# A change to a kernel

A Trainium2 kernel in raw Bass. Each change is traced through the code before it is run; then its result is given, and at the end why.

## The inputs

The reference program's inputs, by name, type and shape:

~~~text
x: float32 [4, 512, 256]
ctx_1024: float32 [4, 1601, 256]
L0_attn_qkv_w: float32 [256, 768]
L0_attn_qkv_b: float32 [768]
L0_attn_out_w: float32 [256, 256]
L0_attn_out_b: float32 [256]
L0_attn_g_attn: float32 [256]
L0_attn_b_attn: float32 [256]
L0_attn_g1: float32 [256]
L0_attn_b1: float32 [256]
L0_attn_g2: float32 [256]
L0_attn_b2: float32 [256]
L0_attn_w_ctx: float32 [256, 256]
L0_attn_w_x: float32 [256, 256]
L0_attn_b_inl: float32 [256]
L0_attn_ff_w1: float32 [256, 1024]
L0_attn_ff_b1: float32 [1024]
L0_attn_ff_w2: float32 [1024, 256]
L0_attn_ff_b2: float32 [256]
L0_xattn_Wq: float32 [256, 512]
L0_xattn_Wk: float32 [256, 512]
L0_xattn_Wv: float32 [256, 512]
L0_xattn_Wo: float32 [512, 256]
L0_xattn_bo: float32 [256]
L0_ffn_packed_weight: int32 [16384]
L0_ffn_weight_scale: float32 [1]
L0_ffn_bias: float32 [256]
L1_attn_W_dq: float32 [256, 64]
L1_attn_W_uq: float32 [64, 256]
L1_attn_W_dkv: float32 [256, 64]
L1_attn_W_uk: float32 [64, 256]
L1_attn_W_uv: float32 [64, 256]
L1_attn_W_o: float32 [256, 256]
L1_xattn_Uq: float32 [256, 128]
L1_xattn_Vq: float32 [256, 128]
L1_xattn_bq: float32 [256]
L1_xattn_Uk: float32 [256, 128]
L1_xattn_Vk: float32 [256, 128]
L1_xattn_bk: float32 [256]
L1_xattn_Uv: float32 [256, 128]
L1_xattn_Vv: float32 [256, 128]
L1_xattn_bv: float32 [256]
L1_xattn_Uo: float32 [256, 128]
L1_xattn_Vo: float32 [256, 128]
L1_xattn_bo: float32 [256]
L1_ffn_Wg: float32 [256, 6]
L1_ffn_bg: float32 [6]
L1_ffn_W1: float32 [6, 256, 512]
L1_ffn_b1: float32 [6, 512]
L1_ffn_W2: float32 [6, 512, 256]
L1_ffn_b2: float32 [6, 256]
L2_attn_log_A_real: float32 [64]
L2_attn_A_imag: float32 [64]
L2_attn_B: float32 [64, 256]
L2_attn_C: float32 [256, 64, 2]
L2_attn_D: float32 [256]
L2_attn_log_step: float32 [1]
L2_xattn_W: float32 [256, 512]
L2_xattn_b: float32 [256]
L2_ffn_base_W: float32 [256, 256]
L2_ffn_base_b: float32 [256]
L2_ffn_disc_mu: float32 [8, 256]
L2_ffn_disc_sigma: float32 [8, 256]
L2_ffn_down_W: float32 [8, 256, 64]
L2_ffn_down_b: float32 [8, 64]
L2_ffn_up_W: float32 [8, 64, 256]
L2_ffn_up_b: float32 [8, 256]
L2_ffn_conv_W: float32 [8, 256, 256]
L2_ffn_conv_b: float32 [8, 256]
L3_attn_qkv_w: float32 [256, 768]
L3_attn_qkv_b: float32 [768]
L3_attn_rq_w: float32 [256, 64]
L3_attn_rq_b: float32 [64]
L3_attn_rkv_w: float32 [256, 128]
L3_attn_rkv_b: float32 [128]
L3_attn_rout_w: float32 [64, 256]
L3_attn_rout_b: float32 [256]
L3_attn_out_w: float32 [256, 256]
L3_attn_out_b: float32 [256]
L3_attn_gl_w: float32 [16, 1]
L3_attn_gr_w: float32 [16, 1]
L3_xattn_Wq: float32 [256, 256]
L3_xattn_bq: float32 [256]
L3_xattn_Wk: float32 [256, 256]
L3_xattn_bk: float32 [256]
L3_xattn_Wv: float32 [256, 256]
L3_xattn_bv: float32 [256]
L3_xattn_Wo: float32 [256, 256]
L3_xattn_bo: float32 [256]
L3_ffn_w1: float32 [256, 1024]
L3_ffn_b1: float32 [1024]
L3_ffn_w2: float32 [1024, 256]
L3_ffn_b2: float32 [256]
~~~

## The kernel

This version passes the check below. Parts that the changes do not touch are left out, as marked.

~~~python
from contextlib import ExitStack, contextmanager
from dataclasses import dataclass, replace
import concourse.bass as bass
from concourse import mybir
F32 = mybir.dt.float32
BF16 = mybir.dt.bfloat16
I32 = mybir.dt.int32
ALU = mybir.AluOpType
ACT = mybir.ActivationFunctionType
AX = mybir.AxisListType
P = 128
B, S, D = 4, 512, 256
M = 1601
TT = S // P
DT = D // P
MT = (M + P - 1) // P
# ... lines 17 to 26 left out
def stage(nc, *signals):
    with ExitStack() as held:
        last, used[:] = used[:], []
        turn = 1 - last[0][0] if last else 0
        sems = [held.enter_context(nc.semaphore(f"{s}_{turn}")) for s in signals]
        with nc.Block() as block:
# ... lines 33 to 37 left out
            yield (block, *sems)
        for _turn, _old, old_held in last:
            old_held.close()
        used.append((turn, sems, held.pop_all()))
# ... lines 42 to 60 left out
    def step(instruction):
        done[0] += 1
        instruction.then_inc(sem, 1)
        engine.wait_ge(sem, done[0])
# ... lines 65 to 74 left out
        sb = lambda name, shape: ctx.enter_context(nc.sbuf_tensor(name, shape, F32))
        self.psum = ctx.enter_context(nc.psum_tensor("psum", [P, BANKS * BANK], F32))
# ... lines 77 to 80 left out
        self.ident = sb("ident", [P, P])
        self.ones = sb("ones", [P, BANK])
# ... lines 83 to 94 left out
    def bank(self, j):
        return self.psum[:, (j % BANKS) * BANK:(j % BANKS + 1) * BANK]
# ... lines 97 to 99 left out
def constants_stage(core, x):
    nc = core.nc
    with ExitStack() as held:
        causal = held.enter_context(nc.sbuf_tensor(core.named("causal"), [P, 2, P], F32))
        with stage(nc, "filled", "x_loaded") as (block, filled, x_loaded):
            @block.gpsimd
            def _(pool):
                pool.memset(core.ident[:], 0.0).then_inc(filled, 1)
                pool.memset(causal[:], 0.0).then_inc(filled, 1)
                pool.memset(core.ones[:], 1.0).then_inc(filled, 1)
# ... lines 110 to 115 left out
                pool.tensor_copy(core.ident16[:], core.ident[:]).then_inc(filled, 1)
# ... lines 117 to 124 left out
def load_stage(core, loads, zeroed=(), ones=()):
    nc = core.nc
    with stage(nc, "padding_zeroed", "loaded_by_sp", "loaded_by_act") as (block, padding_zeroed, by_sp, by_act):
        @block.gpsimd
        def _(pool):
            for z in zeroed:
                pool.memset(z, 0.0).then_inc(padding_zeroed, 1)
            if ones:
                pool.wait_ge(padding_zeroed, len(zeroed))
# ... lines 134 to 136 left out
        def _(sp):
            if zeroed or ones:
                sp.wait_ge(padding_zeroed, len(zeroed) + len(ones))
# ... lines 140 to 144 left out
        def _(act):
            if zeroed or ones:
                act.wait_ge(padding_zeroed, len(zeroed) + len(ones))
# ... lines 148 to 159 left out
def take_turned_stage(core, b):
    nc = core.nc
    with stage(nc, "taken_by_dve", "taken_by_act", "turned_ready", "copied_by_dve", "copied_by_act") as (
            block, taken_by_dve, taken_by_act, turned_ready, copied_by_dve, copied_by_act):
        half = TT // 2
        rows = lambda cut: core.x_all[:, bass.ds(b, 1), cut].rearrange("p o t d -> p (o t) d")
        @block.vector
        def _(dve):
            nc.vector.tensor_copy(core.x[:, 0:half], rows(slice(0, half))).then_inc(taken_by_dve, 1)
# ... lines 169 to 172 left out
        def _(act):
            nc.scalar.copy(core.x[:, half:TT], rows(slice(half, TT))).then_inc(taken_by_act, 1)
            act.wait_ge(turned_ready, 2)
            nc.scalar.copy(core.xT[:, 1], core.bank(1)).then_inc(copied_by_act, 1)
# ... lines 177 to 215 left out
def norm_stage(core, source, out, add=None, total=None):
    nc = core.nc
    with stage(nc, "added", "stats_ready", "moments_ready", "variance_ready", "root_ready", "rstd_ready", "normed") as (
            block, added, stats_ready, moments_ready, variance_ready, root_ready, rstd_ready, normed):
        @block.vector
        def _(dve):
            v = nc.vector
            y = source
            if add is not None:
                y = total
                for t in range(TT):
                    v.tensor_tensor(total[:, t], source[:, t], add[:, t], ALU.add).then_inc(added, 1)
# ... lines 228 to 235 left out
            v.tensor_scalar(core.spread[:], core.moments[:, :, 1], EPS, None, ALU.add).then_inc(variance_ready, 1)
            dve.wait_ge(root_ready, 2)
            v.reciprocal(core.rstd[:], core.root[:]).then_inc(rstd_ready, 1)
# ... lines 239 to 244 left out
        def _(act):
            nc.scalar.activation(core.root[:], core.ones[:, 0:TT], ACT.Sqrt).then_inc(root_ready, 1)
# ... lines 247 to 249 left out
def residual_norm(core, b, delta=None):
    delta = core.delta if delta is None else delta
    norm_stage(core, core.x[:], lambda t: core.x_all[:, bass.ds(b, 1), t].rearrange("p o d -> p (o d)"), add=delta[:], total=delta[:])
def out_of_bank(core, engine, to, scale=None, bias=None, func=None):
    nc = core.nc
    rows, cols = to.shape[0], to.shape[-1]
    def evacuate(bank):
        held = bank[0:rows, 0:cols]
# ... lines 258 to 270 left out
        last = nc.tensor.matmul(out, lhsT, rhs, start=(i == 0), stop=(i == len(terms) - 1))
    return last
def turned(core, source, to, rows=S, scale=None, bias=None, features=DT):
# ... lines 274 to 289 left out
def turned_back(core, source, evacuations, features=DT):
# ... lines 291 to 293 left out
        def multiply(bank, t=t):
# ... lines 295 to 299 left out
def columns_out(core, weight, xT, to, n, m=P, bias=None, func=None, engines=("act", "dve")):
# ... lines 301 to 313 left out
def rows_out(core, xT, weight, n, cols, evacuation, bias_row=None):
# ... lines 315 to 318 left out
        def multiply(bank, t=t, r=r):
# ... lines 320 to 327 left out
        engine = ("act", "dve")[t % 2]
        return engine, out_of_bank(core, engine, to[0:r, t])
    return evacuation
def added_to(core, other, to):
    def evacuation(t, r=P):
        return "dve", lambda bank: core.nc.vector.tensor_tensor(to[0:r, t], bank[0:r, 0:to.shape[2]], other[0:r, t], ALU.add)
# ... lines 334 to 336 left out
def rowed(v):
    return v.rearrange("(a n) -> a n", a=1)
# ... lines 339 to 346 left out
class Heads:
# ... lines 348 to 353 left out
    dh: int
    keys: int
    scale: float
    blocks: object
# ... lines 358 to 360 left out
def parts_stage(core, jobs):
# ... lines 362 to 364 left out
    with stage(nc, "high_ready", "rest_ready", "middle_ready", "low_ready", "parts_stored") as (
            block, high_ready, rest_ready, middle_ready, low_ready, parts_stored):
        @block.scalar
        def _(act):
            for i in range(len(pieces) + 1):
                if i < len(pieces):
                    x, parts, r, t = pieces[i]
                    nc.scalar.copy(parts[0:r, HIGH, t], x[0:r, t]).then_inc(high_ready, 1)
                if i >= 1:
                    x, parts, r, t = pieces[i - 1]
                    act.wait_ge(rest_ready, i)
                    nc.scalar.copy(parts[0:r, MIDDLE, t], x[0:r, t]).then_inc(middle_ready, 1)
# ... lines 377 to 396 left out
    return core.nc.dram_tensor(core.named(name), (PARTS, rows, n), BF16, kind="Internal").ap()
# ... lines 398 to 400 left out
def stacked_loads(engine, a, g, to, parts_of, side, semaphores):
    heads_of = parts_of.rearrange("c (h d) n -> c h d n", d=a.dh)
    for (h0, h1), loaded in zip(load_batches(a.at_once), semaphores):
        for term, rows in enumerate(STACKS[a.dh]):
            for r, parts in enumerate(rows):
                of = heads_of[parts[side], bass.ds(g * a.at_once + h0, h1 - h0)].rearrange("h d n -> d h n")
                engine.dma_start(to[r * a.dh:(r + 1) * a.dh, term, h0:h1], of).then_inc(loaded, 16)
# ... lines 408 to 414 stand in the diff
    here = bass.ds(g * a.at_once, a.at_once)
    if full:
        pool.tensor_copy(vg[:, 0:full], a.v[:, 0:full, here]).then_inc(copied, 1)
    if full < KT:
        r = kt_rows(a.keys, KT - 1)
        pool.tensor_copy(vg[0:r, full], a.v[0:r, full, here]).then_inc(copied, 1)
def value_pieces(a):
# ... lines 422 to 424 left out
def attention_stage(core, a, g, bufs):
    nc = core.nc
    HB, dh = a.at_once, a.dh
    TERMS = STACKS[dh]
    KT = (a.keys + P - 1) // P
    slot = value_slot(dh)
    side_by_side = slot == 32
    stacked = len(TERMS[0]) * dh
# ... lines 433 to 438 stand in the diff
    for q in range(TT):
        bl = a.blocks(q)
        k0, k1 = bl[0][0] * P, min(a.keys, (bl[-1][0] + 1) * P)
        for i, c in enumerate(range(k0, k1, CHUNK)):
            head_chunks.append((q, i, c, min(CHUNK, k1 - c), [(kt, m) for kt, m, _ in bl if m is not None and c <= kt * P < c + CHUNK]))
            chunks_of_tile = max(chunks_of_tile, i + 1)
    CH = len(head_chunks)
    blocks = []
    for kt in range(KT):
        seen = [q for q in range(TT) if any(b[0] == kt for b in a.blocks(q))]
        masks = [(q, next(b[2] for b in a.blocks(q) if b[0] == kt)) for q in seen]
        blocks.append((kt, kt_rows(a.keys, kt), seen[0], len(seen), [(q, m) for q, m in masks if m is not None]))
    BL = len(blocks)
    first_block = [min(i for i, bl in enumerate(blocks) if bl[2] <= q < bl[2] + bl[3]) for q in range(TT)]
    last_block = [max(i for i, bl in enumerate(blocks) if bl[2] <= q < bl[2] + bl[3]) for q in range(TT)]
    order = sorted([(h + (i + 0.5) / CH, 0, h, i) for h in range(HB) for i in range(CH)] +
                   [(h + a.lag + (i + 0.5) / BL, 1, h, i) for h in range(HB) for i in range(BL)])
    plan = []
    turned, behind, outputs = 0, [], []
    for _, stream, h, i in order:
        if stream == 0:
            plan.append(("scores", h, i))
            if turned < h and i >= min(2, CH - 1):
                plan.append(("negative", turned, 0))
                turned += 1
        else:
            while turned <= h:
                plan.append(("negative", turned, 0))
                turned += 1
            plan.append(("shifted", h, i))
            if behind:
                plan.append(("values",) + behind[0])
                if outputs and behind[0][1] == 1 % BL:
                    plan.append(("output", outputs.pop(0), 0))
                if behind[0][1] == BL - 1:
                    outputs.append(behind[0][0])
            behind = [(h, i)]
    plan.append(("values",) + behind[0])
    outputs.append(behind[0][0])
    plan += [("output", h, 0) for h in outputs]
# ... lines 479 to 488 stand in the diff
            for h in range(HB):
                sp.wait_ge(parts_ready, h + 1)
                for part in range(PARTS):
                    sp.dma_start(bufs.largest_row(part, h), bufs.max_parts[:, h % 2, part]).then_inc(largest_loaded[h % 2], 16)
        @block.gpsimd
        def _(pool):
# ... lines 495 to 501 stand in the diff
                negative, parts = bufs.negative[:, h % 2], bufs.max_parts[:, h % 2]
                step(pool.tensor_copy(parts[:, HIGH], negative))
# ... lines 504 to 509 stand in the diff
                n = CH * h + i
                q, _, c, w, masks = head_chunks[i]
                if i == 0 and h in [b[0] for b in batches]:
                    pe.wait_ge(loaded[[b[0] for b in batches].index(h)], 2 * batch_loads(a))
                if n >= 2:
                    pe.wait_ge(maximum_taken, n - 1)
                base = (n % 2) * CHUNK
                for o in range(0, w, BANK):
                    m = min(BANK, w - o)
                    inside = [(kt, mask) for kt, mask in masks if c + o <= kt * P < c + o + m]
# ... lines 520 to 523 left out
                    for j, (kt, mask) in enumerate(inside):
                        at = base + kt * P - c
                        last = nc.tensor.matmul(core.psum[:, at:at + kt_rows(a.keys, kt)], core.ident16[:], mask,
                                                start=False, stop=(j == len(inside) - 1))
                last.then_inc(scores_ready, 1)
            def shifted(h, i):
                e = BL * h + i
                kt, rows, q0, nq, masks = blocks[i]
                if i == 0:
                    pe.wait_ge(largest_loaded[h % 2], 16 * PARTS * (h // 2 + 1))
                if e >= 2:
                    pe.wait_ge(exp_ready, e - 1)
                bank = core.bank(4 + e % 2)
                terms = bufs.shifted_terms(h, slice(kt * P, kt * P + rows), slice(q0 * P, (q0 + nq) * P), rows)
                for t, (lhsT, rhs) in enumerate(terms):
                    last = nc.tensor.matmul(bank[0:rows, 0:nq * P], lhsT, rhs, start=(t == 0), stop=(t == len(terms) - 1 and not masks))
# ... lines 540 to 542 left out
                last.then_inc(shifted_ready, 1)
            def values(h, i):
                e = BL * h + i
                kt, rows, q0, nq, _ = blocks[i]
                pe.wait_ge(exp_ready, e + 1)
                if e == 0 and a.at_once < a.heads:
                    pe.wait_ge(v_copied, value_pieces(a))
                if i == 0 and h >= 1:
                    pe.wait_ge(output_copied, h)
                if side_by_side:
                    for q in range(q0, q0 + nq):
                        last = nc.tensor.matmul(core.bank(6)[32 * q:32 * q + 32, 0:P], vg[0:rows, kt, h],
# ... lines 555 to 562 stand in the diff
                if what == "scores":
                    scores(h, i)
                elif what == "shifted":
                    shifted(h, i)
                elif what == "values":
                    values(h, i)
                else:
                    if last_in_bank_7:
                        pe.wait_ge(*last_in_bank_7)
                    if what == "negative":
                        pe.wait_ge(negative_ready, h + 1)
                        nc.tensor.transpose(core.bank(7)[0:TT, 0:P], bufs.largest[:, h % 2], core.ident[:]).then_inc(negative_turned, 1)
                        last_in_bank_7 = (negative_copied, h + 1)
                    else:
                        pe.wait_ge(output_copied, h + 1)
# ... lines 578 to 586 stand in the diff
        def _(act):
            stacked_loads(act, a, g, qs, a.q_parts, 1, loaded)
            for what, h, i in plan:
                if what == "shifted":
                    e = BL * h + i
                    _, rows, _, nq, _ = blocks[i]
# ... lines 593 to 598 stand in the diff
                    act.wait_ge(values_added, BL * (h + 1))
                    if h >= 1:
                        act.wait_ge(output_turned, h)
# ... lines 602 to 608 stand in the diff
            v = nc.vector
            for what, h, i in plan:
                if what == "scores":
                    n = CH * h + i
                    q, place, _, w, _ = head_chunks[i]
                    dve.wait_ge(scores_ready, n + 1)
                    base = (n % 2) * CHUNK
                    v.reduce_max(bufs.maxima[:, h % 2, q, place:place + 1], core.psum[:, base:base + w], AX.X).then_inc(maximum_taken, 1)
# ... lines 617 to 619 left out
                            dve.wait_ge(negative_turned, h - 1)
                        v.tensor_reduce(bufs.largest[:, h % 2], bufs.maxima[:, h % 2, :, 0:chunks_of_tile], AX.X, ALU.max,
                                        negate=True).then_inc(negative_ready, 1)
                elif what == "negative":
                    dve.wait_ge(negative_turned, h + 1)
                    if h >= 2:
                        dve.wait_ge(parts_ready, h - 1)
                    v.tensor_copy(bufs.negative[:, h % 2], core.bank(7)[0:TT, 0:P]).then_inc(negative_copied, 1)
# ... lines 628 to 634 stand in the diff
                                    ALU.mult).then_inc(out_kept, 1)
            if a.at_once < a.heads:
                dve.wait_ge(out_kept, HB)
                step(v.tensor_copy(a.out[:, :, bass.ds(g * (HB * dh), HB * dh)], og[:]))
@dataclass
class Buffers:
    qs: object
    ks: object
    vg: object = None
# ... lines 644 to 649 stand in the diff
    max_parts: object = None
    share: object = None
    largest_row: object = None
    shifted_terms: object = None
def attention_buffers(core, ctx, a):
    nc = core.nc
    KT = (a.keys + P - 1) // P
    HB, dh = a.at_once, a.dh
    TERMS = STACKS[dh]
    stacked = len(TERMS[0]) * dh
    sb = lambda name, shape, dt=F32: ctx.enter_context(nc.sbuf_tensor(core.named(name), shape, dt))
# ... lines 661 to 669 stand in the diff
        bufs.vg, bufs.og = a.v, a.out
    if behind:
        bufs.largest_row = lambda part, h: bufs.qs[stacked + part:stacked + part + 1, 0, h].rearrange("o (t n) -> o t n", n=P)
        bufs.shifted_terms = lambda h, keys, queries, n: [(bufs.ks[:, 0, h, keys], bufs.qs[:, 0, h, queries])]
        ones = bufs.ks[stacked:rows, 0]
    else:
        largest_rows, ones_rows = sb("largest_rows", [PARTS, HB, S], BF16), sb("ones_rows", [PARTS, P], BF16)
        bufs.largest_row = lambda part, h: largest_rows[part:part + 1, h].rearrange("o (t n) -> o t n", n=P)
        bufs.shifted_terms = lambda h, keys, queries, n: [
            *[(bufs.ks[:, t, h, keys], bufs.qs[:, t, h, queries]) for t in range(len(TERMS))],
            (ones_rows[:, 0:n], largest_rows[:, h, queries])]
        ones = ones_rows[:]
    with stage(nc, "filled") as (block, filled):
        @block.vector
        def _(dve):
            nc.vector.memset(ones, 1.0).then_inc(filled, 1)
            dve.wait_ge(filled, 1)
    return bufs
def attention(core, a, bufs=None):
# ... lines 689 to 698 left out
class TopBuffers:
    qs: object
    ks: object
    vg: object
    og: object
# ... lines 704 to 708 left out
    output: object
# ... lines 710 to 723 left out
    share: object
# ... lines 725 to 731 left out
def top_attention_stage(core, a, bufs, exact_tile=None):
    nc = core.nc
    exact = exact_tile is not None
    HB, NT = (1, 1) if exact else (a.heads, TT)
    dh, M_ = a.dh, a.keys
    (stack,) = STACKS[dh]
    stacked = len(stack) * dh
    KT = (M_ + P - 1) // P
    slot = value_slot(dh)
    OUT = slot * NT
    tiles = [(h, q) for h in range(HB) for q in range(NT)]
    N = len(tiles)
# ... lines 744 to 749 left out
    vg, og = (bufs.vg, bufs.og) if exact else (a.v, a.out)
    GROUP = 1 if exact else 2
    SLOTS = bufs.ks.shape[2] // GROUP
    query_batches = [(x, y) for x, y in ((0, GROUP), (GROUP, HB)) if y > x]
    with stage(nc, *[f"keys_{i}_loaded" for i in range(SLOTS)], "first_queries_loaded", "queries_loaded", "v_copied", "scores_ready", "scores_copied", "first_taken",
               "maximum_ready", "edge_ready", "edge_exp_ready", "low_ready", "exp_ready", "below_ready", "below_taken", "counted",
               "probs_ready", "checked", "probs_turned", "turned_copied", "values_ready", "output_copied", "output_turned", "out_kept",
               "round_step", "last_ready", "bound_ready", "dve_step") as (block, *sems):
        keys_loaded, queries_loaded = sems[:SLOTS], sems[SLOTS:SLOTS + 2]
        (v_copied, scores_ready, scores_copied, first_taken, maximum_ready, edge_ready, edge_exp_ready, low_ready, exp_ready,
         below_ready, below_taken, counted, probs_ready, checked, probs_turned, turned_copied, values_ready, output_copied,
         output_turned, out_kept, round_step, last_ready, bound_ready, dve_step) = sems[SLOTS + 2:]
        @block.sync
        def _(sp):
            keys_of = a.k_parts.rearrange("c (h d) n -> c d h n", d=dh)
            for i, h in enumerate(range(0, HB, GROUP)):
                if i >= SLOTS:
                    sp.wait_ge(scores_ready, NT * (h - (SLOTS - 1) * GROUP))
                at = (i % SLOTS) * GROUP
                here = bass.ds(exact_tile[0], 1) if exact else slice(h, h + GROUP)
                for r, parts in enumerate(stack):
                    sp.dma_start(bufs.ks[r * dh:(r + 1) * dh, 0, at:at + GROUP], keys_of[parts[0], :, here]).then_inc(keys_loaded[i % SLOTS], 16)
        @block.gpsimd
        def _(pool):
            if exact:
                full = M_ // P
                here = bass.ds(exact_tile[0], 1)
                pool.tensor_copy(vg[:, 0:full], a.v[:, 0:full, here]).then_inc(v_copied, 1)
                pool.tensor_copy(vg[0:M_ - full * P, full], a.v[0:M_ - full * P, full, here]).then_inc(v_copied, 1)
# ... lines 779 to 793 left out
        def _(pe):
            def scores(n):
# ... lines 796 to 801 left out
                if n >= 1:
                    pe.wait_ge(scores_copied if exact else exp_ready, n)
# ... lines 804 to 819 left out
            def values(n):
# ... lines 821 to 824 left out
                if q == 0 and h >= 1:
                    pe.wait_ge(output_copied, h)
# ... lines 827 to 831 left out
            def turn_output(h):
                pe.wait_ge(output_copied, h + 1)
                if h >= 1:
                    pe.wait_ge(out_kept, h)
                nc.tensor.transpose(core.bank(7)[:, 0:OUT], bufs.output[0:OUT], core.ident[0:OUT, 0:OUT]).then_inc(output_turned, 1)
# ... lines 837 to 847 left out
        def _(act):
            queries_of = a.q_parts.rearrange("c (h d) n -> c d h n", d=dh)
            for (h0, h1), loaded in zip(query_batches, queries_loaded):
                here = bass.ds(exact_tile[0], 1) if exact else slice(h0, h1)
                tokens = bass.ds(exact_tile[1] * P, P) if exact else slice(0, S)
                for r, parts in enumerate(stack):
                    act.dma_start(bufs.qs[r * dh:(r + 1) * dh, 0, h0:h1, 0:NT * P], queries_of[parts[1], :, here, tokens]).then_inc(loaded, 16)
# ... lines 855 to 870 left out
            for n in range(N + LAG + 1):
                if LAG <= n < N + LAG and (exact or n >= N):
                    copy_turned(n - LAG)
                if n < N:
                    if exact:
# ... lines 876 to 878 left out
                        nc.scalar.copy(bufs.below[:], scores_held).then_inc(scores_copied, 1)
# ... lines 880 to 883 left out
                    nc.scalar.activation(bufs.exps[:, n % 2], bufs.below[:] if exact else scores_held, ACT.Exp, scale=a.scale,
                                         bias=bufs.negmax[:, n % 2:n % 2 + 1]).then_inc(exp_ready, 1)
                    if not exact:
# ... lines 887 to 891 left out
                        act.wait_ge(exp_ready, n + 1)
# ... lines 893 to 904 left out
                if n >= LAG + 1 and (n - LAG) % NT == 0:
                    h = (n - LAG) // NT - 1
                    act.wait_ge(values_ready, NT * (h + 1))
                    if h >= 1:
                        act.wait_ge(output_turned, h)
                    nc.scalar.copy(bufs.output[0:OUT], core.bank(6)[0:OUT, 0:P]).then_inc(output_copied, 1)
        @block.vector
        def _(dve):
            step = stepper(dve, dve_step)
            v = nc.vector
            def take_maximum(n, best):
                if n >= 2:
                    dve.wait_ge(exp_ready if exact else edge_exp_ready, n - 1)
                v.tensor_scalar(bufs.negmax[:, n % 2:n % 2 + 1], best, -a.scale, None, ALU.mult).then_inc(maximum_ready, 1)
            def all_taken(n):
# ... lines 920 to 932 left out
                dve.wait_ge(exp_ready, n + 1)
# ... lines 934 to 974 left out
            def keep_output(h):
                dve.wait_ge(output_turned, h + 1)
                held = core.bank(7)[:, 0:OUT].rearrange("p (t s) -> p t s", s=slot)
                step(v.reciprocal(bufs.share[:, 0:NT], held[:, :, dh]))
                v.tensor_tensor(og[:, 0:NT, h * dh:(h + 1) * dh], held[:, :, 0:dh],
                                bufs.share[:, 0:NT].unsqueeze(2).to_broadcast([P, NT, dh]), ALU.mult).then_inc(out_kept, 1)
# ... lines 981 to 993 left out
            dve.wait_ge(out_kept, HB)
# ... lines 995 to 1003 left out
def top_flag_stage(core, bufs):
    nc = core.nc
    n = bufs.wrong.shape[1]
    with stage(nc, "summed", "flag_ready") as (block, summed, flag_ready):
        @block.tensor
        def _(pe):
            nc.tensor.matmul(core.bank(0)[0:1, 0:n], core.ones[:, 0:1], bufs.wrong[:], start=True, stop=True).then_inc(summed, 1)
        @block.vector
        def _(dve):
            dve.wait_ge(summed, 1)
            nc.vector.tensor_copy(bufs.flags[:], core.bank(0)[0:1, 0:n]).then_inc(flag_ready, 1)
            dve.wait_ge(flag_ready, 1)
def top_attention(core, a):
    nc = core.nc
    KT = (a.keys + P - 1) // P
    H, dh = a.heads, a.dh
    (stack,) = STACKS[dh]
    stacked = len(stack) * dh
    N = H * TT
    with ExitStack() as ctx:
        sb = lambda name, shape, dt=F32: ctx.enter_context(nc.sbuf_tensor(core.named(name), shape, dt))
        bufs = TopBuffers(
            qs=sb("qs", [stacked, 1, H, S], BF16), ks=sb("ks", [stacked, 1, 6, a.keys], BF16), vg=sb("vg", [P, KT, 1, value_slot(dh)]),
            og=sb("og", [P, 1, dh]), exps=sb("exps", [P, 2, a.keys]), below=sb("below", [P, a.keys]), probs=sb("probs", [P, a.keys]),
# ... lines 1028 to 1032 left out
            share=sb("share", [P, TT]), wrong=sb("wrong", [P, N + H + 1]), flags=sb("flags", [1, N + H + 1], I32))
# ... lines 1034 to 1051 left out
        engine = ("act", "dve")[t % 2]
# ... lines 1053 to 1058 left out
class Split:
    def __init__(self, core, ctx, **tiles):
        self.x, self.parts = {}, {}
        for name, (t, n) in tiles.items():
            self.x[name] = ctx.enter_context(core.nc.sbuf_tensor(core.named("whole_" + name), [P, t, n], F32))
            self.parts[name] = ctx.enter_context(core.nc.sbuf_tensor(core.named("parts_" + name), [P, PARTS, t, n], BF16))
    def store(self, core, **scratch):
        parts_stage(core, [(self.x[k], self.parts[k], scratch[k]) for k in scratch])
# ... lines 1067 to 1070 left out
def inputs_stage(core, b, ctx_in, rows, ctxT):
# ... lines 1072 to 1074 left out
    with stage(nc, *[f"context_{i}_loaded" for i in range(len(chunks))], "taken_by_dve", "taken_by_act", "turned_ready",
               "copied_by_act", "copied_by_dve") as (block, *sems):
        context_loaded = sems[:len(chunks)]
        taken_by_dve, taken_by_act, turned_ready, copied_by_act, copied_by_dve = sems[len(chunks):]
        half = TT // 2
# ... lines 1080 to 1083 left out
        def _(sp):
            here = ctx_in[bass.ds(b, 1)]
            for (t, n, r), loaded in zip(chunks, context_loaded):
                if r == P:
                    sp.dma_start(rows[:, t:t + n], here[:, t * P:(t + n) * P].rearrange("o (t p) d -> p (o t) d", p=P)).then_inc(loaded, 16)
                else:
                    assert n == 1
                    sp.dma_start(rows[0:r, t], here[:, t * P:t * P + r].rearrange("o p d -> p (o d)")).then_inc(loaded, 16)
        def copy_out(engine, first, copy, copied):
            for i, (to, n) in enumerate(banks):
                if i % 2 == first:
                    engine.wait_ge(turned_ready, i + 1)
                    copy(to, core.bank(i)[:, 0:n]).then_inc(copied, 1)
            engine.wait_ge(copied, len(banks[first::2]))
        @block.vector
        def _(dve):
            nc.vector.tensor_copy(core.x[:, 0:half], rows_of_x(slice(0, half))).then_inc(taken_by_dve, 1)
            copy_out(dve, 1, nc.vector.tensor_copy, copied_by_dve)
        @block.scalar
        def _(act):
            nc.scalar.copy(core.x[:, half:TT], rows_of_x(slice(half, TT))).then_inc(taken_by_act, 1)
# ... lines 1105 to 1125 left out
def context_load(core, ctx_in, b, rows):
    nc = core.nc
    full = M // P
    with stage(nc, "context_loaded") as (block, context_loaded):
        @block.sync
        def _(sp):
            here = ctx_in[bass.ds(b, 1)]
            sp.dma_start(rows[:, 0:full], here[:, 0:full * P].rearrange("o (t p) d -> p (o t) d", p=P)).then_inc(context_loaded, 16)
            sp.dma_start(rows[0:M - full * P, full], here[:, full * P:M].rearrange("o p d -> p (o d)")).then_inc(context_loaded, 16)
# ... lines 1135 to 1142 left out
        sb = lambda name, shape: ctx.enter_context(nc.sbuf_tensor(core.named(name), shape, F32))
# ... lines 1144 to 1161 left out
        ], zeroed=[v[:]], ones=[v[:, :, :, 16]])
# ... lines 1163 to 1201 left out
def recurrence_stage(core, w_x, drive, state, speed, rest, u, step_size, steps):
# ... lines 1203 to 1205 left out
    turns = [slice(c * W, (c + 1) * W) for _ in range(steps) for c in range(CHUNKS)]
    with stage(nc, "products_ready", "summed", "tanh_ready", "speed_ready", "state_ready", "damped", "rest_ready") as (
            block, products_ready, summed, tanh_ready, speed_ready, state_ready, damped, rest_ready):
# ... lines 1209 to 1218 left out
        def _(dve):
            v = nc.vector
            def update(i):
# ... lines 1222 to 1225 left out
                v.tensor_tensor(speed[:, :, cut], u[:, :, cut], rest[:, :, cut], ALU.add).then_inc(speed_ready, 1)
                dve.wait_ge(speed_ready, i + 1)
                v.scalar_tensor_tensor(out=state[:, :, cut], in0=speed[:, :, cut], scalar=step_size * step_size, in1=state[:, :, cut],
                                       op0=ALU.mult, op1=ALU.add).then_inc(state_ready, 1)
            for i, cut in enumerate(turns):
# ... lines 1231 to 1233 left out
                v.tensor_tensor(u[:, :, cut], core.bank(i % CHUNKS)[:, 0:DT * W].rearrange("p (f n) -> p f n", n=W),
                                drive[:, :, cut], ALU.add).then_inc(summed, 1)
            update(len(turns) - 1)
        @block.scalar
        def _(act):
            for i in range(len(turns) + 1):
                if i < len(turns):
                    cut = turns[i]
                    act.wait_ge(summed, i + 1)
# ... lines 1243 to 1249 left out
            for i, cut in enumerate(turns):
                pool.wait_ge(damped, i + 1)
                pool.wait_ge(state_ready, i + 1)
                pool.tensor_tensor(rest[:, :, cut], rest[:, :, cut], state[:, :, cut], ALU.subtract).then_inc(rest_ready, 1)
def l0_xattn(core, w, ctx_in):
    nc = core.nc
    INNER = w["L0_xattn_Wq"].shape[1]
# ... lines 1257 to 1268 stand in the diff
                ctxT = early.enter_context(nc.sbuf_tensor(core.named("ctxT"), [P, DT, M], F32))
                with ExitStack() as first:
                    inputs_stage(core, b, ctx_in, first.enter_context(nc.sbuf_tensor(core.named("ctx_rows"), [P, MT, D], F32)), ctxT)
                split = Split(core, early, q=(INNER // P, S), k=(INNER // P, M))
                product_stage(core, [
                    *columns_out(core, wq, core.xT, split.x["q"], S), *columns_out(core, wk, ctxT, split.x["k"], M),
                    *rows_out(core, ctxT, wv, M, INNER, values_into(core, v, 64))])
                split.store(core, q=q_parts, k=k_parts)
            attention(core, Heads(k_parts, q_parts, v, o, INNER // 64, 8, 64, M, 64 ** -0.5, all_blocks(M)))
            with ExitStack() as late:
                oT = late.enter_context(nc.sbuf_tensor(core.named("oT"), [P, INNER // P, S], F32))
                product_stage(core, turned(core, o, oT, features=INNER // P))
                product_stage(core, rows_out(core, oT, wo, S, D, into(core, core.delta), bias_row=bo[:]))
            residual_norm(core, b)
def l0_ffn(core, w):
    nc = core.nc
    with ExitStack() as ctx:
        sb = lambda name, shape, dt=F32: ctx.enter_context(nc.sbuf_tensor(core.named(name), shape, dt))
# ... lines 1287 to 1291 left out
        with stage(nc, "dve_step") as (block, dve_step):
            @block.vector
            def _(dve):
                step = stepper(dve, dve_step)
# ... lines 1296 to 1299 left out
        def turn(f):
            def multiply(bank):
                for s in range(4):
                    last = nc.tensor.transpose(bank[:, 64 * s:64 * s + 64], ternary[:, s, f * P:(f + 1) * P], core.ident[0:64, 0:64])
# ... lines 1304 to 1308 left out
        with loop(nc, B) as b:
            take_stage(core, b)
            with stage(nc, "dve_step") as (block, dve_step):
                @block.vector
                def _(dve):
                    step = stepper(dve, dve_step)
                    step(nc.vector.tensor_reduce(peak[:], core.x[:], AX.X, ALU.max, apply_absolute_value=True))
                    step(nc.vector.tensor_scalar(peak[:], peak[:], 1e-5, None, ALU.max))
                    step(nc.vector.reciprocal(gain[:], peak[:]))
                    step(nc.vector.tensor_scalar(gain[:], gain[:], 127.0, None, ALU.mult))
                    step(nc.vector.reciprocal(back[:], gain[:]))
                    for t in range(TT):
                        step(nc.vector.tensor_scalar(xq[:, t], core.x[:, t], gain[:, t:t + 1], None, ALU.mult))
                    step(nc.vector.tensor_scalar(xq[:], xq[:], ROUND, None, ALU.add))
# ... lines 1323 to 1327 left out
            product_stage(core, rows_out(core, core.xT, wT, S, D, lambda t, r: ("dve", lambda bank: (
                nc.vector.scalar_tensor_tensor(out=core.delta[:, t], in0=bank[:, 0:D], scalar=scale[:, 0:1], in1=bias[:],
                                               op0=ALU.mult, op1=ALU.add)))))
            residual_norm(core, b)
def l1_attn(core, w):
    nc = core.nc
    C = w["L1_attn_W_dq"].shape[1]
    with ExitStack() as ctx:
        sb = lambda name, shape: ctx.enter_context(nc.sbuf_tensor(core.named(name), shape, F32))
        w_dq, w_dkv = sb("w_dq", [P, DT, C]), sb("w_dkv", [P, DT, C])
        w_uq, w_uk, w_uv = sb("w_uq", [C, 1, D]), sb("w_uk", [C, 1, D]), sb("w_uv", [C, 1, D])
        v = sb("v", [P, TT, HEADS, value_slot(D // HEADS)])
# ... lines 1340 to 1345 left out
        ], zeroed=[v[:]], ones=[v[:, :, :, 16]])
# ... lines 1347 to 1362 left out
def l1_xattn(core, w, ctx_in):
# ... lines 1364 to 1366 left out
    with ExitStack() as ctx:
        sb = lambda name, shape: ctx.enter_context(nc.sbuf_tensor(core.named(name), shape, F32))
        up = {k: sb("up_" + k, [P, DT, R]) for k in "qkvo"}
        down = {k: sb("down_" + k, [R, 1, D]) for k in "qkvo"}
        bq, bk, bv, bo = sb("bq", [P, DT]), sb("bk", [P, DT]), sb("bv", [1, D]), sb("bo", [1, D])
# ... lines 1372 to 1408 left out
    rows, n = values.shape[1], values.shape[2]
# ... lines 1410 to 1412 left out
    step(nc.vector.scalar_tensor_tensor(out=onehot, in0=counted, scalar=1.0, in1=ties, op0=ALU.is_equal, op1=ALU.mult))
def l1_ffn(core, w):
    nc = core.nc
    E, _, H = w["L1_ffn_W1"].shape
    HT = H // P
    with ExitStack() as ctx:
        sb = lambda name, shape: ctx.enter_context(nc.sbuf_tensor(core.named(name), shape, F32))
# ... lines 1420 to 1461 left out
def experts_stage(core, w1, b1, w2, b2, mix, mixT, hT):
    nc = core.nc
    E, HT = w1.shape[1], hT.shape[2]
    with stage(nc, "hidden_products", "hidden_ready", "out_products", "summed") as (
            block, hidden_products, hidden_ready, out_products, summed):
        @block.tensor
        def _(pe):
# ... lines 1469 to 1476 left out
            def output(e):
                pe.wait_ge(hidden_ready, HT * (e + 1))
                for t in range(TT):
                    pe.wait_ge(summed, TT * e + t + 1)
# ... lines 1481 to 1496 left out
        def _(dve):
            for t in range(TT):
                dve.wait_ge(out_products, t + 1)
                nc.vector.tensor_copy(core.delta[:, t], core.bank(4 + t)[:, 0:D]).then_inc(summed, 1)
            for e in range(E):
                for t in range(TT):
                    dve.wait_ge(out_products, TT * (e + 1) + t + 1)
                    dve.wait_ge(summed, TT * e + t + 1)
                    nc.vector.scalar_tensor_tensor(out=core.delta[:, t], in0=core.bank(4 + t)[:, 0:D], scalar=mix[:, t, e:e + 1],
                                                   in1=core.delta[:, t], op0=ALU.mult, op1=ALU.add).then_inc(summed, 1)
def l2_attn(core, w):
    nc = core.nc
    NS = w["L2_attn_B"].shape[0]
    K = 9
    TWO_PI_HI, TWO_PI_MID, TWO_PI_LO = 6.28125, 0.0019350051879882812, 3.0199159819567e-07
    with ExitStack() as ctx:
        sb = lambda name, shape: ctx.enter_context(nc.sbuf_tensor(core.named(name), shape, F32))
# ... lines 1514 to 1516 left out
        with ExitStack() as early:
            eb = lambda name, shape: early.enter_context(nc.sbuf_tensor(core.named(name), shape, F32))
# ... lines 1519 to 1525 left out
            dt_, are, r, angle, turns, half = eb("dt", [P, 1]), eb("are", [P, 1]), eb("r", [P, 1]), eb("angle", [P, K]), eb("turns", [P, K]), eb("half", [P, K])
# ... lines 1527 to 1529 left out
            with stage(nc, "dve_step", "act_step", "product_ready", "angle_ready", "sines_ready") as (
                    block, dve_step, act_step, product_ready, angle_ready, sines_ready):
                @block.scalar
                def _(act):
# ... lines 1534 to 1540 left out
                    nc.scalar.activation(half[:], half[:], ACT.Sin).then_inc(sines_ready, 1)
                @block.vector
                def _(dve):
# ... lines 1544 to 1557 left out
                    v.tensor_scalar(half[:], angle[:], 0.5, None, ALU.mult).then_inc(angle_ready, 1)
# ... lines 1559 to 1638 left out
        def multiply(bank, c=c):
# ... lines 1640 to 1644 left out
def l2_xattn(core, w, ctx_in):
    nc = core.nc
    with ExitStack() as ctx:
        sb = lambda name, shape: ctx.enter_context(nc.sbuf_tensor(core.named(name), shape, F32))
# ... lines 1649 to 1651 left out
        rows, mean, pooled = sb("rows", [P, MT, D]), sb("mean", [P, DT]), sb("pooled", [1, D])
        with loop(nc, B) as b:
            take_stage(core, b)
            context_load(core, ctx_in, b, rows)
            def sums(bank):
# ... lines 1657 to 1669 left out
        sb = lambda name, shape: ctx.enter_context(nc.sbuf_tensor(core.named(name), shape, F32))
# ... lines 1671 to 1758 left out
def l3_attn(core, w):
    nc = core.nc
    L, CH, HD = 64, S // 64, 16
    with ExitStack() as ctx:
        sb = lambda name, shape: ctx.enter_context(nc.sbuf_tensor(core.named(name), shape, F32))
# ... lines 1764 to 1771 left out
        wo, bo = sb("wo", [P, DT, D]), sb("bo", [1, D])
# ... lines 1773 to 1786 left out
        ], zeroed=[v[:], rvr[:]], ones=[v[:, :, :, HD], rvr[:, :, :, HD]])
        with ExitStack() as early:
            eb = lambda name, shape: early.enter_context(nc.sbuf_tensor(core.named(name), shape, F32))
# ... lines 1790 to 1819 left out
        with loop(nc, B) as b:
# ... lines 1821 to 1844 left out
            with stage(nc, "dve_step", "logit_ready", "gate_ready") as (block, dve_step, logit_ready, gate_ready):
# ... lines 1846 to 1848 left out
                def _(dve):
# ... lines 1850 to 1855 left out
                    v_.tensor_tensor(gate[:], gate[:], gate2[:], ALU.add).then_inc(logit_ready, 1)
# ... lines 1857 to 1867 left out
def l3_xattn(core, w, ctx_in):
    nc = core.nc
    with ExitStack() as ctx:
        sb = lambda name, shape: ctx.enter_context(nc.sbuf_tensor(core.named(name), shape, F32))
        wq, wk, wv = sb("wq", [P, DT, D]), sb("wk", [P, DT, D]), sb("wv", [P, DT, D])
        bq, bk, bv = sb("bq", [P, DT]), sb("bk", [P, DT]), sb("bv", [1, D])
        wo, bo = sb("wo", [P, DT, D]), sb("bo", [1, D])
# ... lines 1875 to 1880 left out
        ], zeroed=[v[:]], ones=[v[:, :, :, 16]])
# ... lines 1882 to 1902 left out
        sb = lambda name, shape: ctx.enter_context(nc.sbuf_tensor(core.named(name), shape, F32))
# ... lines 1904 to 1915 left out
        core = Core(nc, ctx)
# ... lines 1917 to 1945 left out
~~~

## The check

Each version is built for the chip and then run in the instruction-level simulator with its race detector on. The run must end, and the outputs must be finite and agree with the reference within bounds. A version can fail by a data race, a semaphore race, a deadlock, NaN or inf, wrong values, a read of memory that it has not written, or a refusal by the build. The simulator fills memory that was never written with NaN and refuses most reads of bytes that still belong to an earlier tile. The race detector takes semaphore waits and drains, with what follows from them, as order. Queue order serves between TensorE's matmuls and transposes, except in the row-tile case below; on another engine it does not order a compute instruction's write after an earlier compute instruction's read, whatever the distance. It also counts as data races, when nothing orders them, two engines on one PSUM bank and 32-partition quadrant, reads included; two matmuls from different row tiles of one tiling mode into one bank and quadrant; and two Pool instructions in which different Q7 cores both read or both write the same 16 partitions, the cores being counted from each operand's start partition. A wait on an engine's compute instruction covers its earlier compute instructions. Most reads of SBUF or PSUM bytes last written under another tensor's name are refused, padding included.

## Change 1, to the kernel above

~~~diff
--- before.py
+++ after.py
@@ -408,7 +408,7 @@
 def batch_loads(a):
     return 16 * sum(len(rows) for rows in STACKS[a.dh])
 def value_slot(dh):
-    return 32 if dh < 32 else dh + 1
+    return 32 if dh < 32 else dh
 def copy_values(pool, a, g, vg, copied):
     KT = (a.keys + P - 1) // P
     full = KT if kt_rows(a.keys, KT - 1) == P else KT - 1
@@ -433,6 +433,7 @@
     qs, ks, og = bufs.qs, bufs.ks, bufs.og
     vg = bufs.vg
     CHUNK = 2 * BANK
+    HALF = S // 2
     RING = bufs.ring.shape[1]
     head_chunks = []
     chunks_of_tile = 0
@@ -479,10 +480,10 @@
     batches = load_batches(HB)
     with stage(nc, *[f"operands_{i}_loaded" for i in range(len(batches))], "v_copied", "scores_ready", "maximum_taken", "negative_ready",
                "negative_turned", "negative_copied", "gp_step", "parts_ready", "largest_loaded_even", "largest_loaded_odd", "shifted_ready", "exp_ready", "values_added",
-               "output_copied", "output_turned", "out_kept", "dve_step") as (block, *sems):
+               "output_copied", "output_turned", "out_kept", "summed", "dve_step") as (block, *sems):
         loaded = sems[:len(batches)]
         (v_copied, scores_ready, maximum_taken, negative_ready, negative_turned, negative_copied, gp_step, parts_ready,
-         *largest_loaded, shifted_ready, exp_ready, values_added, output_copied, output_turned, out_kept, dve_step) = sems[len(batches):]
+         *largest_loaded, shifted_ready, exp_ready, values_added, output_copied, output_turned, out_kept, summed, dve_step) = sems[len(batches):]
         @block.sync
         def _(sp):
             stacked_loads(sp, a, g, ks, a.k_parts, 0, loaded)
@@ -495,7 +496,7 @@
             if a.at_once < a.heads:
                 copy_values(pool, a, g, vg, v_copied)
             step = stepper(pool, gp_step)
-            for h in range(HB):
+            def split_maxima(h):
                 pool.wait_ge(negative_copied, h + 1)
                 if h >= 2:
                     pool.wait_ge(largest_loaded[h % 2], 16 * PARTS * (h // 2))
@@ -504,6 +505,23 @@
                 step(pool.tensor_tensor(negative, negative, parts[:, HIGH], ALU.subtract))
                 step(pool.tensor_copy(parts[:, MIDDLE], negative))
                 pool.tensor_tensor(parts[:, LOW], negative, parts[:, MIDDLE], ALU.subtract).then_inc(parts_ready, 1)
+            def sum_up(h, i):
+                e = BL * h + i
+                rows = blocks[i][1]
+                sums, block_held = bufs.sums[:, h % 2], bufs.ring[:, e % RING]
+                pool.wait_ge(exp_ready, e + 1)
+                if i == 0:
+                    if h >= 2:
+                        pool.wait_ge(output_turned, h - 1)
+                    pool.tensor_copy(sums, block_held).then_inc(summed, 1)
+                else:
+                    pool.wait_ge(summed, e)
+                    pool.tensor_tensor(sums[0:rows], sums[0:rows], block_held[0:rows], ALU.add).then_inc(summed, 1)
+            for what, h, i in plan:
+                if what == "negative":
+                    split_maxima(h)
+                elif what == "values" and not side_by_side:
+                    sum_up(h, i)
         @block.tensor
         def _(pe):
             def scores(h, i):
@@ -555,8 +573,10 @@
                                                 bufs.ring[0:rows, e % RING, (q - q0) * P:(q - q0 + 1) * P],
                                                 start=(i == first_block[q]), stop=(i == last_block[q]))
                 else:
-                    last = nc.tensor.matmul(core.bank(6)[0:slot, 0:nq * P], vg[0:rows, kt, h], bufs.ring[0:rows, e % RING, 0:nq * P],
-                                            start=(i == 0), stop=(i == BL - 1))
+                    for half in range(2):
+                        last = nc.tensor.matmul(core.bank(6)[half * dh:(half + 1) * dh, 0:HALF], vg[0:rows, kt, h],
+                                                bufs.ring[0:rows, e % RING, half * HALF:(half + 1) * HALF],
+                                                start=(i == 0), stop=(i == BL - 1))
                 last.then_inc(values_added, 1)
             last_in_bank_7 = None
             for what, h, i in plan:
@@ -578,9 +598,13 @@
                         if side_by_side:
                             last = nc.tensor.transpose(core.bank(7)[:, 0:P], bufs.output[:, 0:P], core.ident[:])
                         else:
+                            pe.wait_ge(summed, BL * (h + 1))
                             for q in range(TT):
-                                last = nc.tensor.transpose(core.bank(7)[:, q * slot:(q + 1) * slot], bufs.output[0:slot, q * P:(q + 1) * P],
-                                                           core.ident[0:slot, 0:slot])
+                                half, at = divmod(q * P, HALF)
+                                here = slice(half * dh, (half + 1) * dh)
+                                nc.tensor.transpose(core.bank(7)[:, q * dh:(q + 1) * dh], bufs.output[here, at:at + P], core.ident[here, here])
+                                last = nc.tensor.matmul(core.bank(7)[:, TT * dh + q:TT * dh + q + 1], bufs.sums[:, h % 2, q * P:(q + 1) * P],
+                                                        core.ones[:, 0:1], start=True, stop=True)
                         last.then_inc(output_turned, 1)
                         last_in_bank_7 = (out_kept, h + 1)
         @block.scalar
@@ -593,6 +617,8 @@
                     act.wait_ge(shifted_ready, e + 1)
                     if e >= RING:
                         act.wait_ge(values_added, e - RING + 1)
+                        if not side_by_side:
+                            act.wait_ge(summed, e - RING + 1)
                     nc.scalar.activation(bufs.ring[0:rows, e % RING, 0:nq * P], core.bank(4 + e % 2)[0:rows, 0:nq * P], ACT.Exp,
                                          scale=a.scale).then_inc(exp_ready, 1)
                 elif what == "values" and i == BL - 1:
@@ -602,7 +628,7 @@
                     if side_by_side:
                         nc.scalar.copy(bufs.output[:, 0:P], core.bank(6)[:, 0:P]).then_inc(output_copied, 1)
                     else:
-                        nc.scalar.copy(bufs.output[0:slot, :], core.bank(6)[0:slot, 0:S]).then_inc(output_copied, 1)
+                        nc.scalar.copy(bufs.output[:], core.bank(6)[:, 0:HALF]).then_inc(output_copied, 1)
         @block.vector
         def _(dve):
             step = stepper(dve, dve_step)
@@ -628,7 +654,7 @@
                 elif what == "output":
                     dve.wait_ge(output_turned, h + 1)
                     held = core.bank(7)[:, 0:TT * slot].rearrange("p (t s) -> p t s", s=slot)
-                    step(v.reciprocal(bufs.share[:], held[:, :, dh]))
+                    step(v.reciprocal(bufs.share[:], held[:, :, dh] if side_by_side else core.bank(7)[:, TT * dh:TT * dh + TT]))
                     if a.valid is not None:
                         step(v.tensor_tensor(bufs.share[:], bufs.share[:], a.valid[:], ALU.mult))
                     v.tensor_tensor(og[:, :, h * dh:(h + 1) * dh], held[:, :, 0:dh], bufs.share[:].unsqueeze(2).to_broadcast([P, TT, dh]),
@@ -644,6 +670,7 @@
     og: object = None
     ring: object = None
     output: object = None
+    sums: object = None
     maxima: object = None
     largest: object = None
     negative: object = None
@@ -661,9 +688,11 @@
     behind = stacked + PARTS <= P
     rows = stacked + PARTS if behind else P
     bufs = Buffers(qs=sb("qs", [rows, len(TERMS), HB, S], BF16), ks=sb("ks", [rows, len(TERMS), HB, a.keys], BF16),
-                   ring=sb("ring", [P, 4, S]), output=sb("output", [P, P if value_slot(dh) == 32 else S]),
+                   ring=sb("ring", [P, 4, S]), output=sb("output", [P, P if dh < 32 else S // 2]),
                    maxima=sb("maxima", [P, 2, TT, 2]), largest=sb("largest", [P, 2, TT]), negative=sb("negative", [TT, 2, P]),
                    max_parts=sb("max_parts", [TT, 2, PARTS, P], BF16), share=sb("share", [P, TT]))
+    if dh >= 32:
+        bufs.sums = sb("sums", [P, 2, S])
     if HB < a.heads:
         bufs.vg, bufs.og = sb("vg", [P, KT, HB, value_slot(dh)]), sb("og", [P, TT, HB * dh])
     else:
@@ -1257,12 +1286,12 @@
     with ExitStack() as ctx:
         sb = lambda name, shape: ctx.enter_context(nc.sbuf_tensor(core.named(name), shape, F32))
         wq, wk, wv = (sb(n, [P, DT, INNER]) for n in ("wq", "wk", "wv"))
-        v = sb("v", [P, MT, INNER // 64, 65])
+        v = sb("v", [P, MT, INNER // 64, 64])
         q_parts, k_parts = scratch_for(core, "q_parts", INNER, S), scratch_for(core, "k_parts", INNER, M)
         wo, bo = sb("wo", [P, INNER // P, D]), sb("bo", [1, D])
         load_stage(core, [(wq[:], matrix(w["L0_xattn_Wq"])), (wk[:], matrix(w["L0_xattn_Wk"])),
                           (wv[:], matrix(w["L0_xattn_Wv"])), (wo[:], matrix(w["L0_xattn_Wo"])),
-                          (bo[:], rowed(w["L0_xattn_bo"]))], zeroed=[v[:]], ones=[v[:, :, :, 64]])
+                          (bo[:], rowed(w["L0_xattn_bo"]))])
         o = sb("o", [P, TT, INNER])
         with loop(nc, B) as b:
             with ExitStack() as early:
~~~

### Trace

1. Hunks, in order.
   - `value_slot` returns `dh` instead of `dh + 1` for dh ≥ 32.
   - `HALF = 256` is added.
   - The semaphore `summed` is added to the names and to the unpacking.
   - Pool's head loop becomes `split_maxima(h)`. A new `sum_up(h, i)` joins it, and both are driven by `plan`.
   - PE `values`: one 65-column matmul becomes two 64-column ones into bank 6, at partitions 0:64 and 64:128.
   - PE `output`: waits on `summed`, then four transposes of 64 rows and four one-column matmuls into bank 7.
   - ACT: an extra wait on `summed` before a ring slot is rewritten; the output copy covers 128 partitions by 256 columns.
   - DVE: the reciprocal reads bank 7 columns 256:260.
   - Buffers: `sums` [128, 2, 512] is added and `output` is [128, 256].
   - `l0_xattn`: `v` loses its ones column, and its zeroing and ones fill go.

2. `value_slot`. `side_by_side = slot == 32` would go wrong only for dh = 32. The printed dh values are 64 in `l0_xattn` and 16 where the ones column is 16. For dh 16 the slot stays 32, and `OUT` in the top attention is unchanged.

3. Semaphore unpacking. The names after the two `largest_loaded_*` run shifted, exp, values_added, output_copied, output_turned, out_kept, summed, dve_step. The starred target is followed by the same eight, so it takes exactly two.

4. `v` without zeroing: does anything read an unwritten byte? M = 1601 gives 13 tiles, the last with 65 rows. `values` reads `vg[0:rows, kt, h]`, so rows 65:128 of tile 12 are not read, and `copy_values` also stops at `r`. `values_into(core, v, 64)` has its body left out; `rows_out` hands its evacuations the row count r. `load_stage` guards its waits with `if zeroed or ones`, so SP and ACT wait for nothing there.

5. `sum_up`, by hand, BL = 13.
   - h=0, i=0, e=0: it waits `exp_ready` ≥ 1 and copies ring slot 0, 128 rows, into `sums[:, 0]`; summed = 1.
   - e=1: it waits exp 2 and summed 1, and adds slot 1; summed = 2.
   - e=6: exp 7, summed 6, slot 2.
   - e=12: 65 rows, slot 0, summed = 13. Partitions 65:128 keep their earlier sums, which is right since those keys do not exist.
   - h=2, i=0: it waits `output_turned` ≥ 1, so the PE read of head 0's sums is complete. Pool's own older writes there are covered by the `summed` waits in head 1.

   All operands are fp32 in SBUF and start at partition 0. Core k therefore serves the same 16 partitions in each instruction, and no pair crosses Q7 cores.

6. Ring reuse: can ACT overwrite a block that Pool still reads? At e=4 ACT waits `values_added` ≥ 1 and `summed` ≥ 1. The second is Pool's completion of e=0, the only earlier reader of slot 0 on Pool. At e=16 both waits are 13. The read on each engine is covered.

7. Deadlock: each new wait is compared with the plan.
   - `split_maxima(h)` stands at "negative", before any shifted of that head, so `exp_ready` for head h never depends on a later Pool item.
   - `values` for e follows `shifted` for e in the plan. ACT's `summed` wait at e concerns e−4, which stands earlier.
   - Output h−2 is planned with head h−1's block 1, before values(h, 0). `output_turned` ≥ h−1 is thus an earlier item, and its own wait `summed ≥ BL*(h-1)` concerns sums earlier still.
   - SP's `parts_ready` and DVE's `parts_ready` waits concern earlier negatives.

   Every edge points backwards in the plan, so no cycle forms.

8. Values matmuls. K is 128 or 65 and M is 64, so the row span is the full array; the column tiles sit at 0 and 64. The Trainium skill's PSUM page clears bits per bank and written quadrants. `start=(i == 0)` of the upper half thus clears quadrants 2 and 3 and leaves 0 and 1 alone. Different column tiles may share a bank. With `all_blocks`, every block should cover all four query tiles, giving 512 columns; its body is left out. The copy `bufs.output[:] <- core.bank(6)[:, 0:HALF]` waits on `values_added` of the last block, which covers both halves.

9. Output in bank 7. For q = 0..3, `divmod(q*128, 256)` gives (0,0), (0,128), (1,0), (1,128). The transpose takes `output[0:64]` with `ident[0:64, 0:64]`, then `output[64:128]` with `ident[64:128, 64:128]`. Partitions match, and the diagonal block is an identity. Columns 0:256 hold values and 256:260 hold sums; 260 fp32 fit one bank. A later `start=True` clears bits, not data, and nothing accumulates here.

10. Row tiles: do two of these transposes collide? q=0 and q=1 use rows 0–63, q=2 and q=3 use rows 64–127, and all write bank 7, all four quadrants. Those are different row tiles of one mode, which queue order alone does not order. The sequence is T(q1, low), sum matmul with K = 128, T(q2, high). The matmul `bufs.sums[:, h % 2, ...]` with `core.ones[:, 0:1]` uses all 128 rows. It therefore shares rows with the transpose before it and with the one after, and queue order holds on each of those two edges. T(q1) is before the matmul and the matmul before T(q2), which orders the pair by transitivity. Every low/high pair has such a matmul between them. A detector that judged pairs alone would flag it, so this remains the open point.

11. Between heads: bank 7's next PE use waits `out_kept` or `negative_copied` through `last_in_bank_7`. The last output matmul carries `output_turned`, which covers the earlier transposes, and DVE waits for it before reading.

12. First reads. `sums` is first written by the 128-row copy of block 0, and PE waits `summed ≥ BL*(h+1)` before reading it. `output` is written whole by ACT before PE reads. Space: `sums` adds 4096 bytes, `output` gives back 1024 and `v` gives back 52 bytes per head (416 at 8 heads), so growth is under 3 KiB; the total cannot be formed.

13. Weighing. Values, ring, sums and plan all close on printed waits. The riskiest access is the pair of transposes from row tiles 0 and 64 into bank 7. The full-height sum matmul between them closes it, provided order through an intermediate TensorE instruction counts. If not, a data race comes first. The forecast is a pass, with B as the nearest alternative.

Verdict before the run: it passes the check (chance of passing: 57 in 100).

### Result

The version failed with a data race.

~~~text
PsumBankConflict: PSUM bank conflict (core 0): PE WRITE(psum) and the earlier PE WRITE(psum) both use PSUM bank 7, partitions 0-31, and nothing orders them: the earlier instruction is PE instruction #2925 and engine PE is only synchronized with PE instructions through #2908. PSUM collision: two Tensor Engine matmuls from different row tiles (stationary operands at SBUF partitions 0 and 64, tiling mode 64x128) write the same PSUM bank quadrant (partitions 0-127 and 0-127) without ordering. The PE array runs different row tiles of one tiling mode concurrently; on trn2 this is NRT error 1004 (PSUM_COLLISION) at 4 or more fp32 columns per matmul and silently wrong sums at 1-2 columns.
Prior Instruction I-4216 :  PE Matmult out=[dt.float32@psum_set+3648:[[4096, 128], [1, 64]]] in=[dt.float32@ident_set:[[128, 64], [1, 64]], dt.float32@l0_1_output_68_set+128:[[256, 64], [1, 128]]] start_tensor_calc=True stop_tensor_calc=True is_transpose=True tile_size=(64, 128) tile_position=(0, 0) 
Current Instruction I-4218 :  PE Matmult out=[dt.float32@psum_set+3712:[[4096, 128], [1, 64]]] in=[dt.float32@ident_set+8256:[[128, 64], [1, 64]], dt.float32@l0_1_output_68_set+16384:[[256, 64], [1, 128]]] start_tensor_calc=True stop_tensor_calc=True is_transpose=True tile_size=(64, 128) tile_position=(64, 0) 
~~~

## Trying a fix

Step 10 found this pair and left it open. I-4216, at `tile_position=(0, 0)`, is the q = 1 transpose; I-4218, at (64, 0), is q = 2. The full-height matmul between them does not count as order, so PE stays synchronized only through #2908. A repair can make PE wait for the low half's completion.

~~~diff
--- before.py
+++ after.py
@@ -481,8 +481,8 @@
     with stage(nc, *[f"operands_{i}_loaded" for i in range(len(batches))], "v_copied", "scores_ready", "maximum_taken", "negative_ready",
                "negative_turned", "negative_copied", "gp_step", "parts_ready", "largest_loaded_even", "largest_loaded_odd", "shifted_ready", "exp_ready", "values_added",
-               "output_copied", "output_turned", "out_kept", "summed", "dve_step") as (block, *sems):
+               "output_copied", "output_turned", "out_kept", "summed", "low_half_turned", "dve_step") as (block, *sems):
         loaded = sems[:len(batches)]
         (v_copied, scores_ready, maximum_taken, negative_ready, negative_turned, negative_copied, gp_step, parts_ready,
-         *largest_loaded, shifted_ready, exp_ready, values_added, output_copied, output_turned, out_kept, summed, dve_step) = sems[len(batches):]
+         *largest_loaded, shifted_ready, exp_ready, values_added, output_copied, output_turned, out_kept, summed, low_half_turned, dve_step) = sems[len(batches):]
         @block.sync
         def _(sp):
@@ -606,4 +606,7 @@
                                 last = nc.tensor.matmul(core.bank(7)[:, TT * dh + q:TT * dh + q + 1], bufs.sums[:, h % 2, q * P:(q + 1) * P],
                                                         core.ones[:, 0:1], start=True, stop=True)
+                                if q == TT // 2 - 1:
+                                    last.then_inc(low_half_turned, 1)
+                                    pe.wait_ge(low_half_turned, h + 1)
                         last.then_inc(output_turned, 1)
                         last_in_bank_7 = (out_kept, h + 1)
~~~

The q = 1 sum matmul raises `low_half_turned` once per head, and the wait for h + 1 covers both low transposes before q = 2 is issued. The next head's low transposes already follow `out_kept`, so that direction is closed. The increment stands before its own wait, so no cycle arises. The starred target still takes two semaphores. One more semaphore is needed; a second fault later in the run, hidden until now, is the main remaining risk. Chance of passing: 83 in 100.

The patched version passed the check.

The run confirms that one counted wait per head orders the low pair before the high pair, and that the forecast's second fault did not appear; the patched version was not run on a chip. It cures the fault and keeps the whole change. The wait also covers the q = 1 sum matmul, because the increment stands on it; the reported pair needed only the completion of the low transposes. The printed code shows no other place to mend.

## Why change 1 failed

The deciding rule is the check's: queue order serves between TensorE's matmuls and transposes, except between two from different row tiles of one tiling mode into one bank and quadrant, so an order across those has to come from a semaphore wait or a drain. Two queue-order edges through a full-height matmul did not count.

Before the change all four transposes read `bufs.output[0:slot, ...]`, from partition 0, so there was one row tile and queue order was enough.

Colliding row tiles are a real error on trn2, and the Trainium skill's PSUM page leaves their synchronization to software. Whether the matmul between would keep this pair apart on a chip was not run.

The trace in hindsight. Step 10 went wrong after finding the exact pair: "T(q1) is before the matmul and the matmul before T(q2), which orders the pair by transitivity." It assumed that two queue-order edges compose into an order between row tiles. The loop `for q in range(TT)` held no wait. Step 10 itself noted that a detector judging pairs would flag it, and step 13 named a data race as what would come otherwise, yet the forecast took the unsupported reading.

Step 8's column tiles were rightly passed: the two halves of bank 6 write different partitions, and the patched version keeps them. The counts in steps 5 and 9 hold (13 blocks, 260 columns).

To carry over. When a change slices a matmul's or transpose's contraction partitions so that two row tiles of one mode write the same PSUM bank and quadrant, look for a wait or drain between them; a full-height TensorE instruction in between did not count as order for this checker.
